# A change to a kernel

A Trainium2 kernel in Tile. Each change is traced through the code before it is run; then its result is given, and at the end why.

## The inputs

From the reference program:

~~~python
kernel_name = 'mk_gnn_preln_d1_gnn_r8_08bc4e'
_drawn_inputs = setup_inputs
def setup_inputs(seed: int=0):
    np.random.seed(seed)
    _w = jnp.asarray
    def _rec_inputs():
        import jax
        import jax.numpy as jnp
        _gk = jax.random.key(seed)
        x = -0.0003713 + 1 * jax.random.normal(jax.random.fold_in(_gk, 1), (12500, 128), jnp.float32)
        _s = jax.random.randint(jax.random.fold_in(_gk, 2), (200000,), 0, 12500, jnp.int32)
        _d = jax.random.randint(jax.random.fold_in(_gk, 3), (200000,), 0, 12500, jnp.int32)
        _loop = jnp.arange(12500, dtype=jnp.int32)
        src = jnp.concatenate([_s, _d, _loop])
        dst = jnp.concatenate([_d, _s, _loop])
        _o = jnp.argsort(dst, stable=True)
        src = src[_o]
        dst = dst[_o]
        edge_attr_48 = -4.21973e-05 + 0.999841 * jax.random.normal(jax.random.fold_in(_gk, 12), (412500, 48), jnp.float32)
        return (x, src, dst, edge_attr_48)
    x, src, dst, edge_attr_48 = _rec_inputs()
    def _L0_gnn_setup():
        import jax, jax.numpy as jnp
        import numpy as np
        N_NODES = 12500
        N_EDGES = 200000
        NODE_DIM = 128
        EDGE_DIM = 48
        GLOBAL_DIM = 64
        N_GRAPHS = 64
        HIDDEN = 256
        key = jax.random.key(seed)
        ks = jax.random.split(key, 9)
        nodes = jax.random.normal(ks[0], (N_NODES, NODE_DIM), dtype=jnp.float32)
        edges = jax.random.normal(ks[1], (N_EDGES, EDGE_DIM), dtype=jnp.float32)
        edge_index = jax.random.randint(ks[2], (2, N_EDGES), 0, N_NODES, dtype=jnp.int64)
        batch = jnp.sort(jax.random.randint(ks[3], (N_NODES,), 0, N_GRAPHS, dtype=jnp.int64))
        graph_globals = jax.random.normal(ks[4], (N_GRAPHS, GLOBAL_DIM), dtype=jnp.float32)
        in_dim = NODE_DIM + EDGE_DIM + GLOBAL_DIM
        s1 = 1.0 / np.sqrt(in_dim)
        s2 = 1.0 / np.sqrt(HIDDEN)
        W1 = jax.random.uniform(ks[5], (in_dim, HIDDEN), minval=-s1, maxval=s1, dtype=jnp.float32)
        b1 = jax.random.uniform(ks[6], (HIDDEN,), minval=-s1, maxval=s1, dtype=jnp.float32)
        W2 = jax.random.uniform(ks[7], (HIDDEN, NODE_DIM), minval=-s2, maxval=s2, dtype=jnp.float32)
        b2 = jax.random.uniform(ks[8], (NODE_DIM,), minval=-s2, maxval=s2, dtype=jnp.float32)
        return {'nodes': nodes, 'edges': edges, 'edge_index': edge_index, 'batch': batch, 'graph_globals': graph_globals, 'W1': W1, 'b1': b1, 'W2': W2, 'b2': b2}
    _L0_gnn_all = _L0_gnn_setup()
    _L0_gnn_in = {k: v for k, v in _L0_gnn_all.items() if k in ('graph_globals', 'W1', 'b1', 'W2', 'b2')}
    del _L0_gnn_all
    return {'x': x, 'src': src, 'dst': dst, 'edge_attr_48': edge_attr_48, 'L0_gnn_graph_globals': _L0_gnn_in['graph_globals'], 'L0_gnn_W1': _L0_gnn_in['W1'], 'L0_gnn_b1': _L0_gnn_in['b1'], 'L0_gnn_W2': _L0_gnn_in['W2'], 'L0_gnn_b2': _L0_gnn_in['b2']}
def setup_inputs(seed=0):
    import zlib
    import numpy as np
    out = dict(_drawn_inputs(seed))
    spreads = {}
    factors = {'L0_gnn_b1': 4.149}
    for name, (base, spread) in spreads.items():
        noise = np.random.default_rng([zlib.crc32(name.encode()), seed]).standard_normal(out[name].shape)
        drawn = base * np.exp(spread * noise) if base else spread * noise
        out[name] = jnp.asarray(drawn.astype(out[name].dtype))
    for name, factor in factors.items():
        out[name] = (out[name] * factor).astype(out[name].dtype)
    return out
~~~

## The kernel

This version passes the check below. Parts that the changes do not touch are left out, as marked.

~~~python
from contextlib import ExitStack
from itertools import groupby
import concourse.bass as bass
import concourse.tile as tile
from concourse import mybir
from concourse.bass import ds
from concourse._compat import with_exitstack
from concourse.masks import make_identity
F32 = mybir.dt.float32
I32 = mybir.dt.int32
AF = mybir.ActivationFunctionType
OP = mybir.AluOpType
AX = mybir.AxisListType
ET = mybir.EngineType
PSUM = bass.MemoryType.PSUM
P = 128
EPS = 1e-5
T = 6
CE = P * T
CG = 4
GE = CG * CE
GI = 11
IE = GI * GE
IN = 1024
BN = 512
R = 4
RZ = 2
DF = 3
GSTEP = 93
BACK = 46
WIN = 186
V = 28
ROW = 320
LEAD = 24
NV = 32
SLOTS = [(1, 6), (2, 7), (3, 8), (4, 9), (5,), (10, 11)]
NS = len(SLOTS)
HI = 64
def pieces(g):
    a = GSTEP * g - BACK if g < GI else IN - BACK
    out = []
    for bank, lo, hi in ((0, 0, BN), (1, BN, 2 * BN), (0, 2 * BN, 3 * BN)):
        s, e = max(a, lo), min(a + WIN, hi)
        if s < e:
            out.append((bank, s - lo, s - a, e - s))
    return out
class Flow:
    def __init__(self, nc, tc):
        self.nc, self.tc = nc, tc
        self.of = {"PE": nc.tensor, "ACT": nc.scalar, "DVE": nc.vector, "POOL": nc.gpsimd, "SP": nc.sync}
        self.seq = []
        self.at = None
    def op(self, eng, name, reads, writes, emit, dma=False):
        self.seq.append(dict(eng=eng, name=name, r=tuple(reads), w=tuple(writes), emit=emit, dma=dma, it=self.at))
    def chain(self, eng, name, reads, writes, *fns):
        for n, fn in enumerate(fns):
            self.op(eng, f"{name}.{n}", reads, writes, lambda i, fn=fn: [fn()])
    def order(self, loop):
        lo, hi = loop
        writer, readers, count = {}, {}, {}
        domain = lambda o: "D:" + o["name"] if o["dma"] else o["eng"]
        knows = {e: {} for e in self.of}
        self.body, self.ahead = {}, {e: {} for e in self.of}
        self.first = {}
        for n, o in enumerate(self.seq):
            o["n"] = n
            count[o["name"]] = count.get(o["name"], 0) + 1
            o["count"] = count[o["name"]]
            self.first.setdefault(o["name"], o)
        inside = lambda o: o["it"] is not None and lo <= o["it"] <= hi
        names = {o["name"] for o in self.seq if inside(o)}
        before = None
        for o in self.seq:
            e, known = o["eng"], knows[o["eng"]]
            def learn(d):
                for k, v in d["knew"].items():
                    known[k] = max(known.get(k, -1), v)
                known[domain(d)] = max(known.get(domain(d), -1), d["n"])
# ... lines 79 to 86 left out
            if inside(o):
                for name, back in self.body.get(o["name"], []):
                    for d in self.at_name(name, o["it"] - back):
                        learn(d)
            for n in sorted(deps, reverse=True):
                d = deps[n]
                if known.get(domain(d), -1) >= d["n"]:
                    continue
                if domain(d) == e == domain(o) == "PE":
                    continue
                if not inside(o):
                    o["waits"].append(d)
                elif d["name"] in names:
                    self.body.setdefault(o["name"], []).append((d["name"], o["it"] - d["it"]))
                else:
                    self.ahead[e][d["name"]] = max(self.ahead[e].get(d["name"], 0), d["count"])
                learn(d)
            if domain(o) == e:
                o["knew"] = dict(known)
            else:
                o["knew"] = dict(known)
            for k in o["w"]:
                writer[k] = o
# ... lines 110 to 113 left out
        waited = {d["name"] for o in self.seq for d in o["waits"]}
        waited |= {n for w in self.body.values() for n, _ in w} | {n for w in self.ahead.values() for n in w}
        made, self.sem, self.rank = {}, {}, {}
        for o in self.seq:
            n = o["name"]
            if n not in waited:
                continue
            key = n if n in names or o["dma"] else o["eng"]
            if key not in made:
                made[key] = [self.tc.alloc_semaphore(key.replace(".", "_")), 0]
            self.sem[n] = made[key][0]
            made[key][1] += 1
            self.rank[n, o["count"]] = made[key][1]
        self.extra = {n: 0 for n in waited}
        self.at_lo = {o["name"]: o["count"] for o in self.seq if o["it"] == lo}
        for w in self.body.values():
            for n, back in w:
                self.extra[n] = max(self.extra[n], 1 - (self.at_lo[n] - back))
    def at_name(self, name, it):
        if not hasattr(self, "index"):
            self.index = {}
        if len(self.index) == 0:
            for o in self.seq:
                self.index.setdefault((o["name"], o["it"]), []).append(o)
        return [o for o in self.index.get((name, it), []) if "knew" in o]
    def unit(self, name):
        return 16 if self.first[name]["dma"] else 1
    def prepare(self, eng):
        for n, k in sorted(self.extra.items()):
            if k and self.first[n]["eng"] == eng:
                self.of[eng].sem_inc(self.sem[n], k * self.unit(n))
    def emit(self, o, waits, i):
        eng = self.of[o["eng"]]
        for s, v in waits[1:]:
            eng.wait_ge(s, v)
        made = o["emit"](i)
        if waits:
            made[0]._wait_ge(*waits[0])
        if o["name"] in self.sem:
            made[-1].then_inc(self.sem[o["name"]], self.unit(o["name"]))
    def value(self, d):
        return (self.rank[d["name"], d["count"]] + self.extra[d["name"]]) * self.unit(d["name"])
    def straight(self, some):
        for o in some:
            self.emit(o, [(self.sem[d["name"]], self.value(d)) for d in o["waits"]], o["it"])
    def run(self):
        lo, hi = self.loop
        nc = self.nc
        start = [o for o in self.seq if o["it"] is None or o["it"] < lo]
        body = [o for o in self.seq if o["it"] == lo]
        end = [o for o in self.seq if o["it"] is not None and o["it"] > hi]
        for e in self.of:
            self.prepare(e)
        self.straight([o for o in start if o["eng"] != "PE"])
        regs = {}
        for o in body:
            for n, back in self.body.get(o["name"], []):
                u = self.unit(n)
                key = (o["eng"], u, (self.at_lo[n] - lo - back + self.extra[n]) * u)
                if key not in regs:
                    r = self.of[o["eng"]].alloc_register(f"w_{o['eng']}_{len(regs)}")
                    self.of[o["eng"]].reg_mov(r, key[2] + lo * u)
                    regs[key] = r
        def ahead(e):
            for n, c in sorted(self.ahead[e].items()):
                self.of[e].wait_ge(self.sem[n], (self.rank[n, c] + self.extra[n]) * self.unit(n))
        def repeat(o, i):
            waits = []
            for n, back in self.body.get(o["name"], []):
                u = self.unit(n)
                waits.append((self.sem[n], regs[(o["eng"], u, (self.at_lo[n] - lo - back + self.extra[n]) * u)]))
            self.emit(o, waits, i)
        def count(e):
            for (f, u, _), r in regs.items():
                if e == f:
                    self.of[e].reg_add(r, r, u)
        others = [e for e in self.of if e != "PE"]
        for e in others:
            ahead(e)
        every = {o["name"] for o in self.seq if o["it"] == hi}
        with nc.Fori(lo, hi + 1, 1, engines=[self.of[e].engine for e in others]) as i:
            for e in others:
                mine = [o for o in body if o["eng"] == e]
                for always, some in groupby(mine, lambda o: o["name"] in every):
                    with ExitStack() as last:
                        if not always:
                            last.enter_context(self.of[e].If(i < hi))
                        for o in some:
                            repeat(o, i)
            for e in others:
                count(e)
        own = [o for o in body if o["eng"] == "PE"]
        cut = [o["name"] for o in own].index(self.mark)
        with nc.Fori(0, hi - lo + 2, 1, engines=[nc.tensor.engine]) as j:
            with nc.tensor.If(j > 0):
                for o in own[cut:]:
                    repeat(o, None)
                count("PE")
            with nc.tensor.If(j < 1):
                self.straight([o for o in start if o["eng"] == "PE"])
                ahead("PE")
            with nc.tensor.If(j < hi - lo + 1):
                for o in own[:cut]:
                    repeat(o, None)
        self.straight(end)
def general(tc, x, dst, edge_attr, graph_globals, W1, b1, W2, b2, out):
    nc = tc.nc
    N, D = x.shape
    E, DE = edge_attr.shape
    G = graph_globals.shape[1]
    H = W1.shape[1]
    NCH = -(-E // CE)
    NFULL = E // CE
    TAIL = E - NFULL * CE
    TP = TAIL // T
    NB = -(-NCH // P)
    NH = H // P
    WA = 64
    with tc.tile_pool(name="any", bufs=1) as ap, tc.tile_pool(name="ps_any", bufs=1, space=PSUM) as pp:
        ident = ap.tile([P, P], F32, name="g_ident")
        make_identity(nc, ident)
        iota = ap.tile([P, WA], F32, name="g_iota")
        nc.gpsimd.iota(iota, pattern=[[1, WA]], base=0, channel_multiplier=0, allow_small_or_imprecise_dtypes=True)
        eps = ap.tile([P, 1], F32, name="g_eps")
        nc.vector.memset(eps, EPS)
        aggT = ap.tile([DE, N + WA], F32, name="g_agg")
        nc.vector.memset(aggT, 0.0)
        rel = ap.tile([P, NCH, T], F32, name="g_rel")
        lo_row = ap.tile([1, NB * P], I32, name="g_lo")
        hi_row = ap.tile([1, NB * P], I32, name="g_hi")
        for b in range(NB):
            rows = min(P, NCH - b * P)
            full = min(P, NFULL - b * P)
            di = ap.tile([P, CE], I32, name="g_di")
            nc.sync.dma_start(di[:full], dst[b * P * CE:(b * P + full) * CE].rearrange("(c e) -> c e", e=CE))
            if full < rows:
                n = CE // TAIL
                with nc.allow_non_contiguous_dma(reason="one row"):
                    nc.sync.dma_start(
                        di[full:rows, :n * TAIL].rearrange("a (n e) -> a n e", e=TAIL),
                        dst[None, None, E - TAIL:E].to_broadcast([1, n, TAIL]))
                    nc.sync.dma_start(di[full:rows, n * TAIL:], dst[None, E - TAIL:E - TAIL + CE - n * TAIL])
            df = ap.tile([P, CE], F32, name="g_df")
            nc.vector.tensor_copy(df[:rows], di[:rows])
            sp = ap.tile([P, 2], F32, name="g_sp")
# ... lines 259 to 262 left out
            for s, row in ((0, lo_row), (1, hi_row)):
                pr = pp.tile([1, P], F32, name="g_pr")
                nc.tensor.transpose(pr[:, :rows], sp[:rows, s:s + 1], ident[:rows, :rows])
                nc.vector.tensor_copy(row[:, b * P:b * P + rows], pr[:, :rows])
            dv = df.rearrange("c (p t) -> c t p", t=T)
            for t in range(T):
                pt = pp.tile([P, P], F32, name="g_pt")
                nc.tensor.transpose(pt[:, :rows], dv[:rows, t, :], ident[:rows, :rows])
                nc.scalar.copy(rel[:, b * P:b * P + rows, t], pt[:, :rows])
        def windows(ev, rv, c):
            lo, hi = [nc.values_load(row[0:1, c], min_val=0, max_val=N - 1,
                                     skip_runtime_bounds_check_because="clamped to 0..N-1 on the chip")
                      for row in (lo_row, hi_row)]
            r = ap.tile([P, T], F32, name="g_r")
            nc.vector.tensor_scalar(r, rv, float(WA), None, OP.add)
            with tc.For_i(lo, hi + 1, WA) as at:
                at = nc.s_assert_within(at, 0, N - 1, skip_runtime_bounds_check_because="at most hi")
                nc.vector.tensor_scalar(r, r, float(-WA), None, OP.add)
                oh = ap.tile([P, T, WA], F32, name="g_oh")
                nc.vector.tensor_tensor(oh, iota[:, None, :].to_broadcast([P, T, WA]),
                                        r[:, :, None].to_broadcast([P, T, WA]), OP.is_equal)
                ps = pp.tile([DE, WA], F32, name="g_ps")
                for t in range(T):
                    nc.tensor.matmul(ps, ev[:, t * DE:(t + 1) * DE], oh[:, t, :], start=(t == 0), stop=(t == T - 1))
                nc.vector.tensor_tensor(aggT[:, ds(at, WA)], aggT[:, ds(at, WA)], ps, OP.add)
        with tc.For_i(0, NFULL, 1) as c:
            e = ap.tile([P, T * DE], F32, name="g_e")
            nc.sync.dma_start(e, edge_attr[ds(c * CE, CE)].rearrange("(p t) d -> p (t d)", t=T))
            windows(e, rel[:, ds(c, 1), :].rearrange("p c t -> p (c t)"), ds(c, 1))
        if TAIL:
            e = ap.tile([P, T * DE], F32, name="g_e")
# ... lines 294 to 296 left out
        w1h = ap.tile([D, H], F32, name="g_w1h")
        w1a = ap.tile([DE, H], F32, name="g_w1a")
        w1u = ap.tile([G, H], F32, name="g_w1u")
        w2 = ap.tile([P, NH, D], F32, name="g_w2")
        b1_sb = ap.tile([P, NH], F32, name="g_b1")
        u = ap.tile([G, 1], F32, name="g_u")
        b2_sb = ap.tile([P, D], F32, name="g_b2")
        bias = ap.tile([P, NH], F32, name="g_bias")
        nc.sync.dma_start(w1h, W1[0:D])
        nc.sync.dma_start(w1a, W1[D:D + DE])
        nc.sync.dma_start(w1u, W1[D + DE:D + DE + G])
        nc.sync.dma_start(w2, W2.rearrange("(a p) d -> p a d", p=P))
        with nc.allow_non_contiguous_dma(reason="a few hundred numbers, once"):
            nc.sync.dma_start(b1_sb, b1.rearrange("(a p) -> p a", p=P))
            nc.sync.dma_start(u, graph_globals[0:1].rearrange("a g -> g a"))
        nc.sync.dma_start(b2_sb, b2[None, :].to_broadcast([P, D]))
        pb = pp.tile([P, NH], F32, name="g_pb")
        for a in range(NH):
            nc.tensor.matmul(pb[:, a:a + 1], w1u[:, a * P:(a + 1) * P], u, start=True, stop=True)
        nc.vector.tensor_tensor(bias, pb, b1_sb, OP.add)
        def rows_of(v, a, m):
            return (v[a:a + m] if isinstance(a, int) else v[ds(a, m)])
        def mlp(a, m):
            xt = ap.tile([P, D], F32, name="g_x")
            nc.sync.dma_start(xt[:m], rows_of(x, a, m))
            st = ap.tile([P, 6], F32, name="g_st")
            mv = ap.tile([P, 2], F32, name="g_mv")
            nc.vector.bn_stats(st[:m], xt[:m])
            nc.vector.bn_aggr(mv[:m], st[:m])
            sc = ap.tile([P, 1], F32, name="g_sc")
            sh = ap.tile([P, 1], F32, name="g_sh")
# ... lines 328 to 330 left out
            xn = ap.tile([P, D], F32, name="g_xn")
            nc.scalar.activation(xn[:m], xt[:m], AF.Relu, bias=sh[:m], scale=sc[:m])
            pt = pp.tile([P, P], F32, name="g_pt")
            nc.tensor.transpose(pt[:, :m], xn[:m], ident[:m, :m])
            hT = ap.tile([P, P], F32, name="g_hT")
            nc.scalar.copy(hT[:, :m], pt[:, :m])
            ag = ap.tile([DE, P], F32, name="g_ag")
            av = aggT[:, a:a + m] if isinstance(a, int) else aggT[:, ds(a, m)]
            nc.vector.tensor_scalar(ag[:, :m], av, 0.0, None, OP.add)
            hid = ap.tile([P, NH, P], F32, name="g_hid")
            for k in range(NH):
                ph = pp.tile([P, P], F32, name="g_ph")
                nc.tensor.matmul(ph[:, :m], w1h[:, k * P:(k + 1) * P], hT[:, :m], start=True, stop=False)
                nc.tensor.matmul(ph[:, :m], w1a[:, k * P:(k + 1) * P], ag[:, :m], start=False, stop=True)
                nc.scalar.activation(hid[:, k, :m], ph[:, :m], AF.Relu, bias=bias[:, k:k + 1])
            po = pp.tile([P, D], F32, name="g_po")
            for k in range(NH):
                nc.tensor.matmul(po[:m], hid[:, k, :m], w2[:, k], start=(k == 0), stop=(k == NH - 1))
            ot = ap.tile([P, D], F32, name="g_ot")
            nc.vector.tensor_tensor(ot[:m], po[:m], xt[:m], OP.add)
            nc.vector.tensor_tensor(ot[:m], ot[:m], b2_sb[:m], OP.add)
            nc.sync.dma_start(rows_of(out, a, m), ot[:m])
        whole = N // P * P
        with tc.For_i(0, whole, P) as a:
            mlp(a, P)
        if whole < N:
# ... lines 357 to 370 left out
):
    nc = tc.nc
    N, D = x.shape
    E, DE = edge_attr.shape
    G = graph_globals.shape[1]
    H = W1.shape[1]
    NH = H // P
    NIT = E // IE
    NCH = -(-E // CE)
    NFULL = E // CE
    TAIL = E - NFULL * CE
    TP = TAIL // T
    NG = -(-NCH // CG)
    NB = -(-NCH // P)
    RC = NCH - (NIT * GI + 1) * CG
    RN = N - NIT * IN
# ... lines 387 to 389 left out
    flag = ctx.enter_context(tc.tile_pool(name="flag", bufs=1))
    bad = flag.tile([1, 1], I32)
    sbufs = ExitStack()
    const = sbufs.enter_context(tc.tile_pool(name="const", bufs=1))
    psum = sbufs.enter_context(tc.tile_pool(name="psum", bufs=1, space=PSUM))
    def bank(name):
        return psum.tile([P, BN], F32, name=name)
    S = [bank("s0"), bank("s1")]
    agg = [bank("ax"), bank("ay")]
    pt = bank("pt")
    ph = [bank("ph0"), bank("ph1")]
    po = bank("po")
    lead = const.tile([P, LEAD], F32)
    wide = [const.tile([P, len(p) * CG, ROW], F32, name=f"e{s}") for s, p in enumerate(SLOTS)]
    e = [w[:, :, :T * DE] for w in wide]
    rel = const.tile([P, ((NIT + 1) * GI + 1) * q], F32)
    off = const.tile([P, (NIT + 1) * GI + 1], F32)
    worst = const.tile([P, 3], F32)
    far = const.tile([P, 1], F32)
    farm = const.tile([P, 1], F32)
    rel_i = const.tile([P, GI, q], F32)
    off_i = const.tile([P, GI], F32)
    oh = [const.tile([P, len(p) * q, V], F32, name=f"oh{s}") for s, p in enumerate(SLOTS)]
    pl = [const.tile([P, len(p), WIN], F32, name=f"pl{s}") for s, p in enumerate(SLOTS)]
    ss = [const.tile([P, len(p), DE], F32, name=f"ss{s}") for s, p in enumerate(SLOTS)]
    two = (("a", R), ("b", R), ("r", RZ))
    RR = [r for _, r in two]
    xt = [const.tile([P, r, D], F32, name=f"x{k}") for k, r in two]
    xb = [const.tile([P, r, D], F32, name=f"xb{k}") for k, r in two]
    xn = [const.tile([P, r, D], F32, name=f"xn{k}") for k, r in two]
    hT = [const.tile([P, r, P], F32, name=f"ht{k}") for k, r in two]
    ag = [const.tile([P, r, P], F32, name=f"ag{k}") for k, r in (("s", R), ("r", RZ))]
    hid = [const.tile([P, NH, r, P], F32, name=f"hid{k}") for k, r in two]
    ot = [const.tile([P, r, D], F32, name=f"ot{k}") for k, r in two]
    st = [const.tile([P, r, 6], F32, name=f"st{k}") for k, r in two]
    sm = [const.tile([P, 4, r], F32, name=f"sm{k}") for k, r in two]
    sc = [const.tile([P, r], F32, name=f"sc{k}") for k, r in two]
    sh = [const.tile([P, r], F32, name=f"sh{k}") for k, r in two]
    hold = [const.tile([P, max(NIT - 1, n) * R * D], F32, name=f"hold{k}") for k, n in (("a", -(-(NB + DF) * CE // (R * D))), ("b", 0))]
    ssr = const.tile([P, 2, DE], F32)
    w1h = const.tile([D, H], F32)
    w1a = const.tile([P, H], F32)
    w1u = const.tile([G, H], F32)
    w2 = const.tile([P, NH, D], F32)
    b1_sb = const.tile([P, NH], F32)
    u = const.tile([G, 1], F32)
    b2_sb = const.tile([P, D], F32)
    bias = const.tile([P, NH], F32)
    ident = const.tile([P, P], F32)
    iota_v = const.tile([P, V], F32)
    iota_w = const.tile([P, WIN], F32)
    eps = const.tile([P, 1], F32)
    zero = const.tile([P, 1], F32)
    base = const.tile([P, NIT + 1, GI], F32)
    nmod_i = const.tile([P, 1], I32)
    nmod = const.tile([P, 1], F32)
    m4 = const.tile([P, P // CG], F32)
    a4 = const.tile([P, CG], F32)
    aq = const.tile([P, CG, NV], F32)
    di = [hold[0][:, b * CE:(b + 1) * CE].bitcast(I32) for b in range(NB)]
    df = [hold[0][:, (NB + k) * CE:(NB + k + 1) * CE] for k in range(DF)]
    fc = [const.tile([P, 1], F32, name=f"fc{k}") for k in range(NB)]
    mf = [const.tile([P, P // CG], F32, name=f"mf{k}") for k in range(NB)]
    vv = const.tile([P, NB * P // CG], F32)
    wcol = const.tile([P, 1], F32)
    wmax = const.tile([1, 1], F32)
    f = Flow(nc, tc)
    op = f.op
    A, B, Z = 0, 1, 2
    def dma(eng, name, reads, writes, dst_ap, src_ap):
        def emit(i):
            with nc.allow_non_contiguous_dma(reason="small pieces"):
                return [f.of[eng].dma_start(dst_ap(i) if callable(dst_ap) else dst_ap, src_ap(i) if callable(src_ap) else src_ap)]
        op(eng, name, reads, writes, emit, dma=True)
    def load_dst(b):
        rows = min(P, NCH - b * P)
        full = min(P, NFULL - b * P)
        d = di[b]
        k = f"di{b}"
        dma("SP", f"ld{b}", [], [k], d[:full], dst[b * P * CE:(b * P + full) * CE].rearrange("(c e) -> c e", e=CE))
        if full < rows:
            n = CE // TAIL
            dma("SP", f"ld{b}r", [], [k + "r"], d[full:rows, :n * TAIL].rearrange("a (n e) -> a n e", e=TAIL),
                dst[None, None, E - TAIL:E].to_broadcast([1, n, TAIL]))
            dma("SP", f"ld{b}s", [], [k + "s"], d[full:rows, n * TAIL:], dst[None, E - TAIL:E - TAIL + CE - n * TAIL])
    def span(ap, i, a, n):
        return ap[ds(a(i), n)] if not isinstance(i, int) else ap[a(i):a(i) + n]
    def load_e(s, j, only=None):
        for k, g in enumerate(SLOTS[s]):
            if only not in (None, k):
                continue
            dma("SP", f"le{s}.{k}", [], [f"e{s}.{k}"], e[s][:, k * CG:(k + 1) * CG],
                lambda i, g=g: span(edge_attr, i, lambda i: (i + j) % NIT * IE + g * GE, GE).rearrange("(c p t) d -> p c (t d)", p=P, t=T))
    FULL = NFULL - (NIT * GI + 1) * CG
    def load_rest():
        at = (NIT * GI + 1) * GE
        dma("SP", "lez", [], ["e0.0", "e0.1"], e[0][:, :FULL], edge_attr[at:at + FULL * CE].rearrange("(c p t) d -> p c (t d)", p=P, t=T))
        dma("SP", "lezt", [], ["e0.1", "ezt"], e[0][:TP, FULL], edge_attr[E - TAIL:E].rearrange("(p t) d -> p (t d)", t=T))
    def rows_of(ap, i, a, m, r):
        return span(ap, i, a, m * r).rearrange("(p r) d -> p (r d)", r=r)
    def load_x(k, a, m=P, eng="ACT"):
        r = RR[k]
        dv = xt[k].rearrange("p r d -> p (r d)")
        q = m - m % 16
        dma(eng, f"lx{k}", [], [f"x{k}"], dv[:q], lambda i: rows_of(x, i, a, q, r))
        if q < m:
            dma(eng, f"lx{k}t", [], [f"x{k}t"], dv[q:m], lambda i: rows_of(x, i, lambda i: a(i) + q * r, m - q, r))
    def store(k, a, m=P, eng="SP"):
        r = RR[k]
        dv = ot[k].rearrange("p r d -> p (r d)")
        q = m - m % 16
        dma(eng, f"so{k}", [f"ot{k}"], [], lambda i: rows_of(out, i, a, q, r), dv[:q])
        if q < m:
            dma(eng, f"so{k}t", [f"ot{k}"], [], lambda i: rows_of(out, i, lambda i: a(i) + q * r, m - q, r), dv[q:m])
    flat = base.rearrange("p i g -> p (i g)")
    def dst_shape(b):
        rows = min(P, NCH - b * P)
        return rows, min(P // CG, NG - b * P // CG), b * P // CG
    def dst_1(b):
        rows, n, g0 = dst_shape(b)
        d = di[b]
        k = f"di{b}"
        src = [k] + ([k + "r", k + "s"] if b == NB - 1 else [])
        op("DVE", f"fc{b}", src, [f"fc{b}"], lambda i: [nc.vector.tensor_copy(fc[b][:rows], d[:rows, 0:1])])
        k = b % DF
        op("DVE", f"df{b}", src + [f"fc{b}"], [f"df{k}"], lambda i: [
            nc.vector.tensor_scalar(df[k][:rows], d[:rows], fc[b][:rows], (V - 1) / 2, OP.subtract, OP.subtract)])
        op("DVE", f"mf{b}", [f"fc{b}", "m4"], [f"mf{b}"], lambda i: [nc.vector.tensor_scalar(mf[b][:rows], m4[:rows], fc[b][:rows], None, OP.mult)])
    def dst_2(b):
        rows, n, g0 = dst_shape(b)
        ob, ok = (ph[1], "PH1") if b else (S[0][:, P:], "S0")
        op("PE", f"of{b}", [f"mf{b}", "aq"], [ok], lambda i: [
            nc.tensor.matmul(ob[:, g0:g0 + n], aq[:rows].rearrange("c k n -> c (k n)"), mf[b][:rows, :n], start=True, stop=True, skip_group_check=True)])
        dv = df[b % DF].rearrange("c (p t) -> c t p", t=T)
        rv = rel[:, b * P * T:(b * P + rows) * T].rearrange("p (c t) -> p t c", t=T)
        for t0 in range(0, T, 3):
            key, bk = (("PT", pt), ("PH0", ph[0]), ("PO", po))[(2 * b + t0 // 3) % 3]
            pv = bk[:, :3 * P].rearrange("p (t c) -> p t c", t=3)
            op("PE", f"td{b}.{t0}", [f"df{b % DF}", "ident"], [key],
               lambda i, t0=t0, pv=pv: [nc.tensor.transpose(pv[:, t, :rows], dv[:rows, t0 + t, :], ident[:rows, :rows]) for t in range(3)])
            op("ACT", f"cd{b}.{t0}", [key], [f"rel{b}.{t0}"], lambda i, t0=t0, pv=pv: [nc.scalar.copy(rv[:, t0:t0 + 3], pv[:, :, :rows])])
    def dst_3(bk, key, some):
        g0 = some[0] * (P // CG)
        n = min(NG, (some[-1] + 1) * (P // CG)) - g0
        vs = [f"vv{b}" for b in some]
        op("DVE", f"vv{some[0]}", [key, "base"], vs, lambda i: [
            nc.vector.tensor_tensor(vv[:, g0:g0 + n], bk[:, g0:g0 + n], flat[:, g0:g0 + n], OP.subtract)])
        op("DVE", f"of{some[0]}x", vs + ["nmod"], [f"off{b}" for b in some], lambda i: [
            nc.vector.tensor_scalar(off[:, g0:g0 + n], vv[:, g0:g0 + n], nmod, (WIN - V) / 2, OP.add, OP.add)])
    def farthest():
        op("DVE", "fa", ["rel_i"], ["far"], lambda i: [nc.vector.tensor_reduce(
            far, rel_i.rearrange("p g t -> p (g t)"), AX.X, OP.max, apply_absolute_value=True)])
        op("DVE", "fm", ["far"], ["farm"], lambda i: [nc.vector.tensor_tensor(farm, farm, far, OP.max)])
    def verdict_0():
        v0 = NG - 1
        live = NV * (NCH - v0 * CG)
        vs = [f"vv{b}" for b in range(NB)]
        op("DVE", "w0", vs, ["worst1"], lambda i: [nc.vector.tensor_reduce(worst[:, 0:1], vv[:, :v0], AX.X, OP.max, apply_absolute_value=True)])
        op("DVE", "w1", vs, ["worst2"], lambda i: [nc.vector.tensor_reduce(worst[:live, 1:2], vv[:live, v0:NG], AX.X, OP.max, apply_absolute_value=True)])
        f.chain("DVE", "w2", ["worst1", "worst2"], ["worst"],
            lambda: nc.vector.tensor_reduce(worst[:, 2:3], worst[:, 0:2], AX.X, OP.max),
            lambda: nc.vector.tensor_scalar(worst[:, 2:3], worst[:, 2:3], -(WIN - V) / 2, None, OP.add))
    def verdict_1():
        farthest()
        f.chain("DVE", "wc", ["worst", "farm"], ["wcol"],
            lambda: nc.vector.tensor_scalar(wcol, farm, -(V - 1) / 2, None, OP.add),
            lambda: nc.vector.tensor_tensor(wcol, wcol, worst[:, 2:3], OP.max))
    def verdict_2():
        op("PE", "wt", ["wcol", "ident"], ["S1"], lambda i: [nc.tensor.transpose(S[1][:1, 3 * P:], wcol, ident)])
        f.chain("DVE", "wm", ["S1"], ["wmax", "bad"],
            lambda: nc.vector.tensor_reduce(wmax, S[1][:1, 3 * P:], AX.X, OP.max),
            lambda: nc.vector.tensor_scalar(bad, wmax, 0.0, 1.0, OP.max, OP.min))
    def cols(ap, i, a, n):
        return ap[:, ds(a(i), n)] if not isinstance(i, int) else ap[:, a(i):a(i) + n]
    def fetch(j):
        it = (f.at or 0) + j
        g0, g1 = it * GI + 1, min(NG, (it + 1) * GI + 1)
        m = GI * CG
        blocks = [b for b in range(NB) if b * P < g1 * CG and (b + 1) * P > g0 * CG]
        rv = rel_i.rearrange("p g t -> p (g t)")
        op("DVE", "fr", ["relz"] + [f"rel{b}.{t0}" for b in blocks for t0 in (0, 3)], ["rel_i"], lambda i: [nc.vector.tensor_scalar(
            rv, cols(rel, i, lambda i: ((i + j) * GI + 1) * q, m * T), 0.0, None, OP.add)])
    def fetch_off(j):
        it = (f.at or 0) + j
        g0, g1 = it * GI + 1, min(NG, (it + 1) * GI + 1)
        blocks = [b for b in range(NB) if b * P < g1 * CG and (b + 1) * P > g0 * CG]
        op("DVE", "fo", ["offz"] + [f"off{b}" for b in blocks], ["off_i"], lambda i: [nc.vector.tensor_scalar(
            off_i, cols(off, i, lambda i: (i + j) * GI + 1, GI), 0.0, None, OP.add)])
    def onehot(name, o, reads, r):
        k, n = r.shape[1], r.shape[2]
        ov = o.rearrange("p (k n) v -> p k n v", k=k)
        op("DVE", f"oh{name}", reads + ["iota_v"], [f"oh{name}"], lambda i: [nc.vector.tensor_tensor(
            ov, iota_v[:, None, None, :].to_broadcast([P, k, n, V]), r[:, :, :, None].to_broadcast([P, k, n, V]), OP.is_equal)])
    def windows(name, out, reads, o):
        op("DVE", f"pl{name}", reads + ["iota_w"], [f"pl{name}"], lambda i: [
            nc.vector.tensor_scalar(out[:, j], iota_w, o[j], None, OP.is_equal) for j in range(len(o))])
    def onehots(s):
        g = SLOTS[s]
        onehot(s, oh[s], ["rel_i"], rel_i[:, g[0] - 1:g[0]] if len(g) == 1 else rel_i[:, g[0] - 1:g[1]:g[1] - g[0]])
    def places(s):
        windows(s, pl[s], ["off_i"], [off_i[:, v - 1:v] for v in SLOTS[s]])
    def add_up(name, k, o, ev, sv, reads, n):
        m = -(-n // CG)
        op("PE", f"su{name}", [f"oh{name}"] + reads, [f"S{k}"], lambda i: [
            nc.tensor.matmul(
                S[k][NV * c:NV * c + V, j * DE:(j + 1) * DE], o[:, (j * CG + c) * T + t], ev[:, j * CG + c, t * DE:(t + 1) * DE],
                start=(t == 0), stop=(t == T - 1), skip_group_check=True)
            for j in range(m) for t in range(T) for c in range(min(CG, n - j * CG))])
        op("ACT", f"ss{name}", [f"S{k}"], [f"ss{name}"], lambda i: [nc.scalar.copy(sv.rearrange("p j d -> p (j d)"), S[k][:, :m * DE])])
    def sums(s):
        m = len(SLOTS[s])
        add_up(s, s % 2, oh[s], e[s], ss[s], [f"e{s}.{j}" for j in range(m)], m * CG)
    def place(s, fresh=(), part=None):
# ... lines 603 to 605 left out
        seen = set()
        def emit(i):
            seen.clear()
            out = []
            for _, j, bk, at, frm, w in todo:
                h = HI * bk
                out.append(nc.tensor.matmul(agg[bk][h:h + DE, at:at + w], sv[:, j], pv[:, j, frm:frm + w],
                                            start=bk in fresh and bk not in seen, stop=True, skip_group_check=True))
                seen.add(bk)
            return out
        op("PE", f"pc{s}" + ("" if part is None else f".{part}"), [f"ss{s}", f"pl{s}"], [f"bk{b}" for b in sorted({v[2] for v in todo})], emit)
    def stats(k, m=P):
        op("DVE", f"st{k}", [f"x{k}", f"x{k}t"], [f"st{k}"], lambda i: [nc.vector.bn_stats(st[k][:m, r], xt[k][:m, r]) for r in range(RR[k])])
    def variance(k, m=P):
        s = sm[k][:m]
        op("DVE", f"sm{k}.0", [f"st{k}"], [f"sm{k}a"], lambda i: [
            nc.vector.tensor_tensor(s[:, 0:2], st[k][:m, :, 1:3].rearrange("p r c -> p c r"), st[k][:m, :, 4:6].rearrange("p r c -> p c r"), OP.add)])
        op("DVE", f"sm{k}.1", [f"st{k}"], [f"sm{k}b"], lambda i: [
            nc.vector.tensor_tensor(s[:, 2], st[k][:m, :, 1], st[k][:m, :, 4], OP.subtract)])
        f.chain("DVE", f"sm{k}.2", [f"sm{k}a"], [f"sm{k}b"],
            lambda: nc.vector.tensor_tensor(s[:, 2], s[:, 2], s[:, 2], OP.mult),
            lambda: nc.vector.scalar_tensor_tensor(s[:, 3], s[:, 2], D / 4.0, s[:, 1], OP.mult, OP.add))
        op("ACT", f"sq{k}", [f"sm{k}b", "eps"], [f"sc{k}"], lambda i: [nc.scalar.activation(sc[k][:m], s[:, 3], AF.Sqrt, bias=eps[:m], scale=1.0 / D)])
    def shift(k, m=P):
        s = sm[k][:m]
        f.chain("DVE", f"sh{k}", [f"sm{k}a"], [f"sc{k}", f"sh{k}"],
            lambda: nc.vector.reciprocal(sc[k][:m], sc[k][:m]),
            lambda: nc.vector.scalar_tensor_tensor(sh[k][:m], s[:, 0], -0.5, sc[k][:m], OP.mult, OP.mult))
    def norm(k, m=P):
        op("ACT", f"xn{k}", [f"x{k}", f"x{k}t", f"sc{k}", f"sh{k}"], [f"xn{k}"], lambda i: [
            nc.scalar.activation(xn[k][:m, r], xt[k][:m, r], AF.Relu, bias=sh[k][:m, r:r + 1], scale=sc[k][:m, r:r + 1]) for r in range(RR[k])])
    def add_b(k, m=P):
        op("POOL", f"xb{k}", [f"x{k}", f"x{k}t", "b2"], [f"xb{k}"], lambda i: [
            nc.gpsimd.tensor_tensor(xb[k][:m], xt[k][:m], b2_sb[:m, None, :].to_broadcast([m, RR[k], D]), OP.add)])
    def turn(k, m=P, bk=None, key="PT", eng="ACT"):
        pv = (pt if bk is None else bk)[:, :RR[k] * P].rearrange("p (r c) -> p r c", r=RR[k])
        copy = nc.scalar.copy if eng == "ACT" else nc.vector.tensor_copy
        op("PE", f"tu{k}", [f"xn{k}", "ident"], [key], lambda i: [nc.tensor.transpose(pv[:, r, :m], xn[k][:m, r], ident[:m, :m]) for r in range(RR[k])])
        op(eng, f"hT{k}", [key], [f"hT{k}"], lambda i: [copy(hT[k][:, :, :m], pv[:, :, :m])])
    def sums_out(k, m=P):
        h, r = HI * (k % 2), RR[k]
        op("ACT", f"ag{k}", [f"bk{k % 2}"], [f"ag{k}"], lambda i: [
            nc.scalar.copy(ag[k // 2][h:h + DE, :, :m], agg[k % 2][h:h + DE, :m * r].rearrange("p (c r) -> p r c", r=r))])
    def layer_x(name, key, o, k, a, first=True, m=P):
        op("PE", f"hh{name}", [f"hT{k}", "w1h"], [key], lambda i: [
            nc.tensor.matmul(o, w1h[:, a * P:(a + 1) * P], hT[k][:, :, :m], start=first, stop=False, skip_group_check=True)])
    def layer_e(name, key, o, k, a, m=P):
        h = HI * (k % 2)
        op("PE", f"ha{name}", [f"ag{k}", "w1a", "w1b"], [key], lambda i: [
            nc.tensor.matmul(o, w1a[h:h + DE, a * P:(a + 1) * P], ag[k // 2][h:h + DE, :, :m], start=False, stop=True, skip_group_check=True)])
    def relu(name, key, o, k, a, m=P, eng="ACT"):
        if eng == "ACT":
            op("ACT", f"hi{name}", [key, "bias"], [f"hid{k}.{a}"], lambda i: [
                nc.scalar.activation(hid[k][:, a, :, :m], o, AF.Relu, bias=bias[:, a:a + 1])])
        else:
            op("DVE", f"hi{name}", [key, "bias"], [f"hid{k}.{a}"], lambda i: [
                nc.vector.tensor_scalar(hid[k][:, a, :, :m], o, bias[:, a:a + 1], 0.0, OP.add, OP.max)])
    middle = [(a, k) + v for a, bs in enumerate(((("PH0", ph[0]), ("PH1", ph[1])), (("PT", pt), ("PO", po)))) for k, v in enumerate(bs)]
    def layers(fn):
        for a, k, key, bk in middle:
            fn(f"{k}.{a}", key, bk.rearrange("p (r c) -> p r c", r=R), k, a)
    def second(k, m=P, bk=None, key="PO", keep=None):
        ov = (po if bk is None else bk)[:, :RR[k] * D].rearrange("p (r d) -> p r d", r=RR[k])
        op("PE", f"w2{k}", [f"hid{k}.{a}" for a in range(NH)] + ["w2"], [key], lambda i: [
            nc.tensor.matmul(ov[:m, r], hid[k][:, a, r, :m], w2[:, a], start=(a == 0), stop=(a == NH - 1)) for r in range(RR[k]) for a in range(NH)])
        if keep is None:
            op("DVE", f"ot{k}", [key, f"xb{k}"], [f"ot{k}"], lambda i: [nc.vector.tensor_tensor(ot[k][:m], ov[:m], xb[k][:m], OP.add)])
        else:
            op("DVE", f"ho{k}", [key, f"xb{k}"] + (["spare"] if k == A else []), [f"hold{k}.{keep(f.at)}"], lambda i: [nc.vector.tensor_tensor(
                cols(hold[k], i, lambda i: keep(i) * (R * D), R * D).rearrange("p (r d) -> p r d", r=R), ov, xb[k], OP.add)])
    def store_held():
        for j in range(NIT - 1):
            for k in (A, B):
                dma("SP", "soh", [f"hold{k}.{j}"], [], rows_of(out, j, lambda j: j * IN + k * BN, P, R), hold[k][:, j * R * D:(j + 1) * R * D])
    def prologue():
# ... lines 681 to 686 left out
                load_x(A, lambda i: 0, eng="SP")
                load_x(B, lambda i: BN, eng="SP")
            for k in (0, 1):
                if (s, k) != (5, 1) and k < len(SLOTS[s]):
                    load_e(s, 1, k)
        load_x(Z, lambda i: NIT * IN, RN // RZ, eng="SP")
        pool = lambda name, w, fn, r=(): op("POOL", name, r, w, lambda i: [fn()])
        pool("id0", ["ident"], lambda: nc.gpsimd.memset(ident, 0.0))
        pool("id1", ["ident"], lambda: nc.gpsimd.affine_select(
            out=ident, in_=ident, compare_op=OP.not_equal, fill=1.0, base=0, pattern=[[-1, P]], channel_multiplier=1), ["ident"])
        pool("s5z", ["ss5"], lambda: nc.gpsimd.memset(ss[5][:, 0], 0.0))
        pool("io0", ["nmod_i"], lambda: nc.gpsimd.iota(nmod_i, pattern=[[0, 1]], base=0, channel_multiplier=1))
        pool("io1", ["iota_v"], lambda: nc.gpsimd.iota(iota_v, pattern=[[2, V]], base=1 - V, channel_multiplier=0, allow_small_or_imprecise_dtypes=True))
        pool("io2", ["base"], lambda: nc.gpsimd.iota(base, pattern=[[IN, NIT + 1], [GSTEP, GI]], base=(WIN - V) // 2 - BACK, channel_multiplier=0,
                                                     allow_small_or_imprecise_dtypes=True))
        pool("io3", ["iota_w"], lambda: nc.gpsimd.iota(iota_w, pattern=[[1, WIN]], base=0, channel_multiplier=0, allow_small_or_imprecise_dtypes=True))
        pool("offz", ["offz"], lambda: nc.gpsimd.memset(off[:, NG:], 0.0))
        dma("POOL", "lw1u", [], ["w1u"], w1u, W1[D + DE:D + DE + G])
        dma("POOL", "lu", [], ["u"], u, graph_globals[0:1].rearrange("a g -> g a"))
        dma("POOL", "lb1", [], ["b1"], b1_sb, b1.rearrange("(a p) -> p a", p=P))
        dma("POOL", "lw1h", [], ["w1h"], w1h, W1[0:D])
        dma("POOL", "lw1a", [], ["w1a"], w1a[0:DE], W1[D:D + DE])
        dma("POOL", "lw1b", [], ["w1b"], w1a[HI:HI + DE], W1[D:D + DE])
        dma("POOL", "lw2", [], ["w2"], w2, W2.rearrange("(a p) d -> p a d", p=P))
        dma("POOL", "lb2", [], ["b2"], b2_sb, b2[None, :].to_broadcast([P, D]))
        pool("relz", ["relz"], lambda: nc.gpsimd.memset(rel[:, NCH * T:], 0.0))
        op("DVE", "c0", [], ["eps", "zero", "worst1", "worst2"], lambda i: [
            nc.vector.memset(zero, 0.0), nc.vector.memset(eps, EPS), nc.vector.memset(worst, 0.0)])
        op("DVE", "sz", [], ["S0", "S1"], lambda i: [nc.vector.memset(S[k][:, :2 * DE], 0.0) for k in range(2)])
        blank = lambda name, key, dst_ap, shape: op("ACT", name, ["zero"], [key], lambda i: [
            nc.scalar.copy(dst_ap, zero[:shape[0]].to_broadcast(shape) if len(shape) == 2 else zero[:shape[0], :, None].to_broadcast(shape))])
        op("ACT", "c1", ["eps"], ["sc0"], lambda i: [nc.scalar.activation(sc[0][:, 0:1], eps, AF.Sqrt, bias=eps)])
        for k in (A, B):
            for a in range(NH):
                blank(f"hidz{k}.{a}", f"hid{k}.{a}", hid[k][:, a], [P, R, P])
            blank(f"xbz{k}", f"xb{k}", xb[k], [P, R, D])
        f.chain("DVE", "nm", [], ["nmod_i", "nmod"],
            lambda: nc.vector.tensor_scalar(nmod_i, nmod_i, NV - 1, None, OP.bitwise_and),
            lambda: nc.vector.tensor_copy(nmod, nmod_i))
        op("DVE", "m4", ["ident"], ["m4"], lambda i: [nc.vector.tensor_reduce(m4, ident.rearrange("c (g k) -> c g k", k=CG), AX.X, OP.add)])
        f.chain("DVE", "aq", ["ident"], ["a4", "aq"],
            lambda: nc.vector.tensor_reduce(a4, ident.rearrange("c (g k) -> c k g", k=CG), AX.X, OP.add),
            lambda: nc.vector.tensor_copy(aq, a4[:, :, None].to_broadcast([P, CG, NV])))
        op("DVE", "c3", ["iota_v"], ["iota_v"], lambda i: [nc.vector.tensor_scalar(iota_v, iota_v, 0.5, None, OP.mult)])
        for b in range(NB):
            dst_1(b)
            dst_2(b)
        dst_3(S[0][:, P:], "S0", [0])
        onehot(5, oh[5][:, q:], ["rel0.0", "rel0.3"], rel[:, :q].rearrange("p (g t) -> p g t", g=1))
        op("PE", "su5", ["oh5", "e5.1"], ["S1"], lambda i: [
            nc.tensor.matmul(S[1][NV * c:NV * c + V, DE:2 * DE], oh[5][:, (CG + c) * T + t], e[5][:, CG + c, t * DE:(t + 1) * DE],
                             start=(t == 0), stop=(t == T - 1), skip_group_check=True)
            for t in range(T) for c in range(CG)])
        load_e(5, 1, 1)
        op("ACT", "ss5", ["S1"], ["ss5"], lambda i: [nc.scalar.copy(ss[5][:, 1], S[1][:, DE:2 * DE])])
        fetch(1)
        onehots(0)
        onehots(1)
        windows(5, pl[5], ["off0"], [off[:, 0:1], off[:, 0:1]])
        op("PE", "bi", ["w1u", "u"], ["PH1"], lambda i: [
            nc.tensor.matmul(ph[1][:, NG + a:NG + a + 1], w1u[:, a * P:(a + 1) * P], u, start=True, stop=True, skip_group_check=True) for a in range(NH)])
        onehots(2)
        op("DVE", "bj", ["PH1", "b1"], ["bias"], lambda i: [nc.vector.tensor_tensor(bias, ph[1][:, NG:NG + NH], b1_sb, OP.add)])
        dst_3(ph[1], "PH1", range(1, NB))
        fetch_off(1)
        places(0)
        places(1)
        op("DVE", "spare", [], ["spare"] + [f"di{b}" for b in range(NB)] + [f"di{NB - 1}r", f"di{NB - 1}s"] + [f"df{k}" for k in range(DF)],
           lambda i: [nc.vector.memset(hold[0][:, 0:1], 0.0)])
        for s in (3, 4, 5):
            onehots(s)
        for s in (2, 3, 4):
            places(s)
        op("DVE", "f0", ["rel0.0", "rel0.3"], ["farm"], lambda i: [nc.vector.tensor_reduce(farm, rel[:, :q], AX.X, OP.max, apply_absolute_value=True)])
    def body(it):
        f.at = it
        def add_slots(*some):
            for s in some:
                sums(s)
                if it < NIT - 1:
                    load_e(s, 1)
# ... lines 768 to 789 left out
        for k in (A, B):
            second(k, P, ph[k], f"PH{k}", keep)
        for k in (A, B):
            add_b(k)
# ... lines 794 to 811 left out
    def epilogue():
# ... lines 813 to 821 left out
        rest = lambda j, c: P if j * CG + c < FULL else TP
        op("PE", "sur", ["oh0", "oh1", "e0.0", "e0.1", "ezt"], ["S0"], lambda i: [
            nc.tensor.matmul(S[0][NV * c:NV * c + V, j * DE:(j + 1) * DE], oh[j][:rest(j, c), c * T + t], e[0][:rest(j, c), j * CG + c, t * DE:(t + 1) * DE],
                             start=(t == 0), stop=(t == T - 1), skip_group_check=True)
            for j in range(2) for t in range(T) for c in range(min(CG, RC - j * CG))])
        op("ACT", "ssr", ["S0"], ["ssr"], lambda i: [nc.scalar.copy(ssr.rearrange("p j d -> p (j d)"), S[0][:, :2 * DE])])
        place(5, (0,), 0)
        turn(Z, m, S[1], "S1")
        verdict_0()
        verdict_1()
        todo = [(j,) + v for j, g in enumerate((1, 2)) for v in pieces(g)]
        op("PE", "pcr", ["ssr", "pl0", "pl1"], ["bk0"], lambda i: [
            nc.tensor.matmul(agg[bk][:DE, at:at + w], ssr[:, j], pl[j][:, 0, frm:frm + w], start=False, stop=True, skip_group_check=True)
            for j, bk, at, frm, w in todo])
        sums_out(Z, m)
        zr = [S[0][:, a * RN:(a + 1) * RN].rearrange("p (r c) -> p r c", r=RZ) for a in range(NH)]
        for a in range(NH):
            layer_x(f"z{a}", "S0", zr[a], Z, a, a == 0, m)
        for a in range(NH):
            layer_e(f"z{a}", "S0", zr[a], Z, a, m)
        for a in range(NH):
            relu(f"z{a}", "S0", zr[a], Z, a, m)
        second(A, P, ph[A], "PH0")
        store(A, lambda i: (i - 1) * IN)
        verdict_2()
        second(B, P, ph[B], "PH1")
        store(B, lambda i: (i - 1) * IN + BN, eng="ACT")
        second(Z, m, pt, "PT")
        store(Z, lambda i: i * IN, m)
        for e_ in f.of:
            op(e_, f"rb{e_}", ["bad"], [], lambda i, e_=e_: [f.of[e_].reg_load(flag_of[f.of[e_].engine], bad[0:1, 0:1])])
    flags = nc.alloc_registers("bad")
    flag_of = {r.engine: r for r in flags}
    prologue()
    for it in range(NIT):
        body(it)
    epilogue()
    f.at = NIT + 1
    ends = [f"ot{k}" for k in range(3)] + [f"x{k}" for k in (A, B)] + [f"hold{k}.{j}" for k in (A, B) for j in range(NIT - 1)]
    op("SP", "end", [], ends, lambda i: [nc.sync.nop(nofuse=True)])
    f.order((0, NIT - 1))
    f.mark = "su3"
    tc.mark_branch_hint_location("skip", engines=[ET.PE, ET.DVE])
    with tc.tile_critical(no_gpsimd_drain=True):
        f.run()
    isbad = nc.snap(flags, min_val=0, max_val=1)
    sbufs.close()
    with tc.If(isbad >= 1, label="skip"):
        general(tc, x, dst, edge_attr, graph_globals, W1, b1, W2, b2, out)
_INS = ["x", "dst", "edge_attr_48", "L0_gnn_graph_globals", "L0_gnn_W1", "L0_gnn_b1", "L0_gnn_W2", "L0_gnn_b2"]
_OUTS = [((12500, 128), "float32")]
def kernel(**inputs):
    import numpy as _np
    import concourse.bacc as _bacc
    import concourse.tile as _tile
    from concourse import mybir as _mybir
    from concourse.bass_utils import run_bass_kernel_spmd as _run
    nc = _bacc.Bacc("TRN2", target_bir_lowering=False, num_devices=1)
    arrays, args = {}, []
    for name in _INS:
        a = _np.ascontiguousarray(inputs[name])
        arrays[f"in_{name}_dram"] = a
        args.append(nc.dram_tensor(f"in_{name}_dram", a.shape, _mybir.dt.from_np(a.dtype), kind="ExternalInput").ap())
    for i, (shape, dtype) in enumerate(_OUTS):
        dt = _mybir.dt.from_np(_np.dtype(dtype))
        args.append(nc.dram_tensor(f"out_{i}_dram", shape, dt, kind="ExternalOutput").ap())
    with _tile.TileContext(nc) as tc:
        kernel_body(tc, *args)
    r = _run(nc, [arrays], core_ids=[0])
    got = tuple(r.results[0][f"out_{i}_dram"] for i in range(len(_OUTS)))
    return got[0]
~~~

## The check

Each version is built for the chip and then run in the instruction-level simulator with its race detector on. The run must end, and the outputs must be finite and agree with the reference within bounds. A version can fail by a data race, a semaphore race, a deadlock, NaN or inf, wrong values, a read of memory that it has not written, or a refusal by the build. The simulator fills memory that was never written with NaN and refuses most reads of bytes that still belong to an earlier tile. Tile gives a tile its slot at its first write; tiles of one tag take their slots in the order in which the code first writes them, while other ready work may be reordered; a deadlock over slots is found when the kernel is built.

## Change 1, to the kernel above

~~~diff
--- before.py
+++ after.py
@@ -202,19 +202,23 @@
                             repeat(o, i)
             for e in others:
                 count(e)
+        self.straight([o for o in start if o["eng"] == "PE"])
+        ahead("PE")
         own = [o for o in body if o["eng"] == "PE"]
-        cut = [o["name"] for o in own].index(self.mark)
-        with nc.Fori(0, hi - lo + 2, 1, engines=[nc.tensor.engine]) as j:
-            with nc.tensor.If(j > 0):
-                for o in own[cut:]:
-                    repeat(o, None)
-                count("PE")
-            with nc.tensor.If(j < 1):
-                self.straight([o for o in start if o["eng"] == "PE"])
-                ahead("PE")
-            with nc.tensor.If(j < hi - lo + 1):
-                for o in own[:cut]:
-                    repeat(o, None)
+        with nc.Fori(lo, hi + 1, 1, engines=[nc.tensor.engine]) as j:
+            for brief, some in groupby(own, lambda o: o["name"] in self.brief):
+                some = list(some)
+                if not brief:
+                    for o in some:
+                        repeat(o, None)
+                    continue
+                with nc.tensor.If(j > lo):
+                    for o in some:
+                        repeat(o, None)
+                with nc.tensor.If(j < lo + 1):
+                    for o in some:
+                        repeat(dict(o, emit=self.brief[o["name"]]), None)
+            count("PE")
         self.straight(end)
 def general(tc, x, dst, edge_attr, graph_globals, W1, b1, W2, b2, out):
     nc = tc.nc
@@ -860,7 +864,7 @@
     ends = [f"ot{k}" for k in range(3)] + [f"x{k}" for k in (A, B)] + [f"hold{k}.{j}" for k in (A, B) for j in range(NIT - 1)]
     op("SP", "end", [], ends, lambda i: [nc.sync.nop(nofuse=True)])
     f.order((0, NIT - 1))
-    f.mark = "su3"
+    f.brief = {f"w2{k}": lambda i, k=k: [nc.tensor.matmul(ph[k][:, 0:1], hid[k][:, 0, 0], w2[:, 0, 0:1], start=True, stop=True)] for k in (A, B)}
     tc.mark_branch_hint_location("skip", engines=[ET.PE, ET.DVE])
     with tc.tile_critical(no_gpsimd_drain=True):
         f.run()
~~~

### Trace

1. Hunk one, in `Flow.run`: the rotated PE loop (trips 0 to hi-lo+1, cut at `self.mark`) becomes a plain `Fori(lo, hi + 1)`. The PE start operations and `ahead("PE")` move in front of it. Names found in `self.brief` are emitted twice, under `If(j > lo)` and `If(j < lo + 1)`. It touches the PE instruction order, the semaphores of `w20` and `w21`, and the PE wait registers. Hunk two: `f.mark` goes and `f.brief` comes. It touches PSUM banks `ph[0]` and `ph[1]` column 0, `hid[k][:, 0, 0]` and `w2[:, 0, 0:1]`.

2. Sizes. IE = 11*4*768 = 33792, so NIT = 412500 // 33792 = 12, lo = 0 and hi = 11. NCH = 538, NG = 135, NB = 5.

3. Does the PE order change? The old trip j=0 ran start, `ahead`, `own[:cut]`. Trip j=1 ran `own[cut:]`, `count("PE")`, `own[:cut]`. Trip j=12 ran only `own[cut:]` and the count. Flattened, that is start, ahead, then own, count twelve times. The new code gives start, ahead, then j = 0..11 each running own then count. The sequences are equal apart from the brief substitution.

4. Do the wait values hold? Registers start at `key[2] + lo * u` and `reg_add(r, r, u)` runs once per trip, after every PE operation. Trip 0 uses the base, trip 5 the base plus 5u, trip 11 the base plus 11u. The old `count` also ran once per iteration at the same point. The register loads stand before all loops, so the values are unchanged.

5. Does a start operation on PE now block some other engine? `self.straight` for PE is written after the others' `Fori`, but that loop names `engines=[... others]` only, so PE has its own stream. In the old code too the PE start stood after that loop in the text. `prepare` runs at the top for every engine, so the `extra` increments still lead. No new cycle appears.

6. Do the twin Ifs double or lose an increment? j > 0 and j < 1 are complementary. Each arm calls `repeat`, which collects waits by `o["name"]` and emits `made[-1].then_inc(self.sem[o["name"]], ...)`. The copy `dict(o, emit=...)` keeps name and engine. Thus exactly one increment of `w20` and one of `w21` occurs per trip, at j=0 by the brief matmul. The increment rides on the matmul itself, which the Trainium skill's page "PSUM — Partial Sum Buffer" requires for a completion signal. No semaphore race follows.

7. Python details. `f.brief` is set before `f.run()`. `some = list(some)` keeps the group for two passes. The lambda binds `k=k`, and `emit` calls it with i = None, which it ignores. `self.mark` has no reader left among the printed lines. Nothing raises there.

8. Is the brief matmul legal? `hid[k]` is [P, NH, r, P], so `hid[k][:, 0, 0]` is a [128, 128] stationary operand. `w2` is [P, NH, D], so `w2[:, 0, 0:1]` is [128, 1]. Output `ph[k][:, 0:1]` is [128, 1] F32 inside one bank. Reads: `hidz{k}.0` writes all of `hid[k][:, 0]` before the loop, and `w2` comes by `lw2`. PE's waits ahead of `w2{k}` cover hid, w2 and PH{k}. Legal, and both operands are written; the product is 0 in column 0 of every partition.

9. Who reads what the brief matmul replaces? In `body`, `second(k, P, ph[k], f"PH{k}", keep)` takes the `keep` arm, whose consumer is `ho{k}`: `nc.vector.tensor_tensor(cols(hold[k], ...), ov, xb[k], OP.add)`. There `ov` is `[:, :RR[k] * D]` = 4*128 = 512 columns, the whole bank. The full `w2{k}` wrote all of them, with 4 groups r of 128 columns each. The brief one writes 1 of 512. Does `ho{k}` run on trip 0? It has it == lo, so it is in the DVE body, and its guard can only be `If(i < hi)`, which lets i=0 through. The DVE loop was not changed, so on trip 0 it reads columns 1..511 that the brief matmul did not write.

10. Do those columns hold earlier finite data? For `ph[0]`, the prologue's `td` transposes use `bk[:, :3 * P]`, columns 0..383. Index (2b + t0//3) % 3 equals 1 at b=0, t0=3 and at b=2, t0=0, so those columns hold finite dst differences. Columns 384..511 get no printed prologue write. For `ph[1]`, `of{b}` for b = 1..4 writes `g0:g0+n`, columns 32..134. `bi` writes NG + a, columns 135 and 136. Columns 0..31, apart from the new column 0, and 137..511 get no printed write. The op `sz` memsets only `S[k][:, :2 * DE]`. The blanks cover `hid` and `xb`, not PSUM.

11. Could an operation of the body fill the bank on trip 0 before `second`? The printed `layers` do write PH0 and PH1 whole through `middle`. But `hid` and `xb` are blanked in the prologue, and `add_b` stands after `second` in the body, so `second` on trip 0 belongs to the previous set and `xb` is still zero. The layers of the current set write `hid` anew through `relu`, which places them after `second`. `turn` defaults to `pt`, and its printed call outside body uses `S[1]`. Lines 768 to 789 and parts of prologue are left out; a `turn` into `ph[k]` there would fill all 512 columns, but no printed line shows one.

12. What does the read give? The simulator fills unwritten memory with NaN, and the matmul's start flag clears written-bits, not data, by the Trainium skill's PSUM page; it puts no value into the other columns. So `ho0` sees NaN in columns 384..511 and `ho1` in most of its bank. NaN plus xb = 0 is NaN, written into `hold[k]` at slot keep(0).

13. Does that NaN stay dead? `store_held` stores slots 0..10. Twelve trips of `ho` write them and trips 1..11 carry the eleven real results, so the slot of trip 0 is presumably rewritten later; `keep` itself is left out. If so, the output is finite, yet a NaN has been read and produced on the way. The old code avoided this: hid zero times w2 gave a full bank of zeros, and xb was zero.

14. Stale data in the finite columns is harmless under the same rewriting. The ordering `ho{k}` after `w2{k}`, and the next PH{k} writer after `ho{k}`, is untouched, so no bank conflict between PE and DVE is added.

15. Weighing: loop order, registers, semaphores and operand legality all close. The open fault is step 9 to 12: `ho` reads 512 columns of `ph[k]` on trip 0 while only one was produced, and the printed writers leave PSUM columns never written. It is certain on every schedule that the printed lines allow, and it shows as NaN from the fill rather than as bytes of an earlier tile. The remaining doubt is a hidden body line that fills the banks first. The forecast is NaN on the way.

Verdict before the run: it produces NaN or inf (chance of passing: 35 in 100).

### Result

The version read memory that it had not written, or went out of bounds.

~~~text
RuntimeError: Attempt to read data for psum tensor ph0_70 (id: 6) accessed memory that's partially uninitialized
~~~

## Trying a fix

Step 9 found it, steps 10 to 12 drew its outcome: `ph0_70` (id: 6) is the bank named "ph0", `ph[0]`, likely read by `ho0` on trip 0. The simulator refused the partly unwritten read instead of passing NaN on. The same slip holds for `ph[1]`.

~~~diff
--- before.py
+++ after.py
@@ -865,5 +865,5 @@
     op("SP", "end", [], ends, lambda i: [nc.sync.nop(nofuse=True)])
     f.order((0, NIT - 1))
-    f.brief = {f"w2{k}": lambda i, k=k: [nc.tensor.matmul(ph[k][:, 0:1], hid[k][:, 0, 0], w2[:, 0, 0:1], start=True, stop=True)] for k in (A, B)}
+    f.brief = {f"w2{k}": lambda i, k=k: [nc.tensor.matmul(ph[k].rearrange("p (r c) -> p r c", r=R), hid[k][:, 0, 0], hid[k][:, 0], start=True, stop=True)] for k in (A, B)}
     tc.mark_branch_hint_location("skip", engines=[ET.PE, ET.DVE])
     with tc.tile_critical(no_gpsimd_drain=True):
~~~

One matmul per bank now writes all 128 partitions and R * P = 512 columns, exactly what `ho{k}` reads. Both operands lie in `hid[k][:, 0]`, zeroed by `hidz{k}.0` and covered by PE's waits ahead of `w2{k}`, so the result is zero as before the change. Shape and size match `layer_x`, and each arm still gives one increment. The remaining risk is a left-out line or a later fault in the unrotated loop that this read hid. Chance of passing: 88 in 100.

The patched version passed the check.

The run confirms that one whole-bank matmul per bank closes the refused read; nothing was run on a chip. It cures the fault and adds no ordering: trip 0 again gives `ho{k}` defined zeros. It gives up the one-column width, though one matmul still replaces the eight of `w2{k}`. Zeroing both banks in the prologue would be another place. The run does not name the reader, nor test `ph[1]` alone.

## Why change 1 failed

The deciding rule, that a read of never-written PSUM is refused, comes from the message. Before the change the full `w2{k}` protected these lines: zeroed `hid` times `w2` filled the bank ahead of `ho{k}`. On a chip the columns would hold what earlier kernels left, or 0.0 in a fresh process, by the Trainium skill's page "PSUM — Partial Sum Buffer", and trip 0's slot is apparently rewritten (`keep` is not printed), so likely only the checker objects (not run). If so, the patch changes on a chip only values that are overwritten before they are stored.

The trace in hindsight. The trace found the right cause, but the forecast kind was wrong: the read itself was refused, before any NaN arose. Steps 9 and 10 decided it.

Step 12, "`ho0` sees NaN", and step 15, "it shows as NaN from the fill", are false: the simulator stopped at the read. Step 13's "a NaN has been read and produced on the way" is false for the same reason.

Step 10 is incomplete: the index is also 1 at b=3, t0=3, (6 + 1) % 3; the columns stay 0 to 383.

Step 11 rested on left-out body lines; the result settles that nothing there had filled `ph[0]` whole before the read. Step 13 guessed that the slot of trip 0 is rewritten. The pass supports this: `store_held` stores every slot 0 to 10, and zeros left from trip 0 in one of them would have been wrong values. The call of `store_held` and `keep` itself are not printed.

To carry over. When a first-trip instruction is shortened to write less, check that every unchanged consumer's read range has been written, by whatever instruction, before the read, and expect a refused read rather than NaN where the simulator tracks PSUM writes.
